# A change to a kernel

A Trainium2 kernel in raw Bass. Each change is traced through the code before it is run; then its result is given, and at the end why.

## The inputs

The reference program's inputs, by name, type and shape:

~~~text
L0_attn_a_x: float32 [4, 1024, 128]
L0_attn_a_wq: float32 [128, 128]
L0_attn_a_aq: float32 [16, 128]
L0_attn_a_bq: float32 [128, 16]
L0_attn_a_wk: float32 [128, 128]
L0_attn_a_ak: float32 [16, 128]
L0_attn_a_bk: float32 [128, 16]
L0_attn_a_wv: float32 [128, 128]
L0_attn_a_av: float32 [16, 128]
L0_attn_a_bv: float32 [128, 16]
L0_attn_a_wo: float32 [128, 128]
L0_attn_a_ao: float32 [16, 128]
L0_attn_a_bo: float32 [128, 16]
L0_attn_b_Wq: float32 [128, 128]
L0_attn_b_bq: float32 [128]
L0_attn_b_Wkd: float32 [128, 64]
L0_attn_b_bkd: float32 [64]
L0_attn_b_Wku: float32 [32, 256]
L0_attn_b_bku: float32 [256]
L0_attn_b_Wo: float32 [128, 128]
L0_attn_b_bo: float32 [128]
L0_ffn_router_w: float32 [8, 128]
L0_ffn_w1: float32 [8, 512, 128]
L0_ffn_w2: float32 [8, 128, 512]
~~~

## The kernel

This version passes the check below. Parts that the changes do not touch are left out, as marked.

~~~python
from contextlib import ExitStack
import concourse.bass as bass
from concourse import mybir
ALU = mybir.AluOpType
ACT = mybir.ActivationFunctionType
AX = mybir.AxisListType
F32 = mybir.dt.float32
BF16 = mybir.dt.bfloat16
U32 = mybir.dt.uint32
P = 128
D = 128
B = 4
S = 1024
NT = B * S
TILES = NT // P
H = 16
HD = D // H
EPS = 1e-5
NEG = -1e30
HG = 4
GROUPS = B * (H // HG)
QB = S // P
CH = 512
PARTS = 3
ROWS = PARTS * PARTS * HD
MROW = 96
VW = 32
# ... lines 28 to 33 stand in the diff
NDIAG = sum(j >= 4 * c for c, j in UNITS)
LAST = {c: max(u for u, (cc, _) in enumerate(UNITS) if cc == c) for c in (0, 1)}
PBUF = 4
LAG = 2
def unit_cols(u):
    c, j = UNITS[u]
# ... lines 40 to 45 left out
        first = min(keys, CH)
# ... lines 47 to 57 left out
RING = 3
# ... lines 59 to 63 left out
    order, s, done = [], 0, 0
# ... lines 65 to 73 left out
        mixed = sorted([(f, 0, n, a) for n, (f, a) in enumerate(zip(starts, atoms))]
                       + [((n + 0.5) / len(steps), 1, n, a) for n, a in enumerate(steps)])
        mixed = [a for *_, a in mixed]
# ... lines 77 to 87 left out
ORDER = plan()
# ... lines 89 to 97 left out
    return (len(START) if first else len(START) + PER_GROUP * g - 1), 0
def index_in_group(item, first, last=False):
    flat = [i for u in ORDER for i in u if i[0] in ("step", "max", "out") and not skipped(i[0], i[2], first, last)]
    return flat.index(item)
HALF_STEPS_AT = {f: index_in_group(("step", HALF_STEPS - 1, 0), f) for f in (True, False)}
def out_index(g, c, first, last):
# ... lines 104 to 110 stand in the diff
        stats = sb("stats", [P, TILES, 6], F32)
        mean = sb("mean", [P, TILES], F32)
        half = sb("half", [P, TILES], F32)
        sq = sb("sq", [P, TILES], F32)
        var = sb("var", [P, TILES], F32)
        std = sb("std", [P, TILES], F32)
        rstd = sb("rstd", [P, TILES], F32)
# ... lines 118 to 123 stand in the diff
            with dve.Fori(0, TILES // 4) as i:
                for t, k in ((4 * i, k) for k in range(4)):
                    nc.vector.bn_stats(stats[:, t + k, :], x[:, t + k, :]).then_inc(stats_done, 1)
            dve.wait_ge(stats_done, TILES)
            me, mo, ve, vo = (stats[:, :, k] for k in (1, 4, 2, 5))
            nc.vector.tensor_tensor(mean[:], me, mo, ALU.add).then_inc(small, 1)
# ... lines 130 to 147 left out
        def _(pe):
            for g in range(TILES // 4):
                pe.wait_ge(xn_ready, 4 * (g + 1))
                if g >= 2:
                    pe.wait_ge(copied, g - 1)
                for k in range(4):
                    last = nc.tensor.transpose(bank[g % 2][:, k * P:(k + 1) * P], xn[:, 4 * g + k, :],
                                               ident[:])
                last.then_inc(turned, 1)
        @block.scalar
        def _(act):
            act.wait_ge(small, 7)
            nc.scalar.activation(std[:], var[:], ACT.Sqrt).then_inc(std_done, 1)
            for g in range(TILES // 4):
# ... lines 162 to 168 stand in the diff
        sem = lambda n: ctx.enter_context(nc.semaphore(f"{tag}_{n}"))
        ps = lambda n: [ctx.enter_context(nc.psum_tensor(f"{tag}_{n}{i}", [P, CH], F32)) for i in range(2)]
        qk_bank, v_bank, l_bank = ps("qk"), ps("v"), ps("l")
        parts = [sb(f"parts{i}", [P, PARTS, CH], BF16) for i in range(2)]
# ... lines 173 to 180 stand in the diff
            for c in range(N):
                src = xnT[:, c * CH:(c + 1) * CH]
                if latent:
                    if c >= 2:
                        pe.wait_ge(l_done, c - 1)
                    nc.tensor.matmul(l_bank[c % 2][0:64, :], latent["wkd"][:], src, start=True,
# ... lines 187 to 206 left out
        def _(act):
            for c in range(N):
                if latent:
                    act.wait_ge(l_ready, c + 1)
                    if c >= 2:
                        act.wait_ge(v_ready, c - 1)
                    nc.scalar.activation(gl[c % 2][:], l_bank[c % 2][0:64, :], ACT.Gelu,
                                         bias=latent["bkd"][:, 0:1]).then_inc(l_done, 1)
                for s in range(2):
# ... lines 216 to 222 stand in the diff
                    else:
                        nc.scalar.activation(parts[n % 2][:, 0, :], qk_bank[n % 2][:], ACT.Identity,
                                             bias=b).then_inc(first_done, 1)
                    act.wait_ge(rest_done, n + 1)
                    nc.scalar.activation(parts[n % 2][:, 1, :], rest[n % 2][:], ACT.Copy).then_inc(second_done, 1)
        @block.vector
        def _(dve):
            for c in range(N):
# ... lines 231 to 240 left out
                seq, half = divmod(c, S // CH)
                groups = v_sb[:, seq * (H // HG):(seq + 1) * (H // HG), 4 * half:4 * half + 4, :]
                dst = groups.rearrange("p g k w -> p k g w")
# ... lines 244 to 249 left out
        def store(eng, c, s):
            seq, half = divmod(c, S // CH)
            n = ROWS if s == 0 else PARTS * HD
            for a in range(PARTS):
                for copy in range(STORES[s] // PARTS):
                    row = (a * (STORES[s] // PARTS) + copy) * HD
                    dst = bass.AP((q_dram, k_dram)[s].tensor, (seq * H * n + row) * S + half * CH,
# ... lines 257 to 259 left out
        def _(pool):
            for n in range(2 * N):
                c, s = divmod(n, 2)
                pool.wait_ge(second_done, n + 1)
                nc.gpsimd.tensor_tensor(parts[s][:, 2, :], rest[s][:], parts[s][:, 1, :],
                                        ALU.subtract).then_inc(third_done, 1)
# ... lines 266 to 279 stand in the diff
        ps = lambda n, s: ctx.enter_context(nc.psum_tensor(f"{tag}_{n}", s, F32))
        sem = lambda n: ctx.enter_context(nc.semaphore(f"{tag}_{n}"))
        qT = [sb(f"qT{i}", [P, 2, HG, CH], BF16) for i in range(2)]
        kT = [sb(f"kT{i}", [P, HG, S], BF16) for i in range(2)]
        v = [sb(f"v{i}", [P, QB, HG, VW], F32) for i in range(2)]
# ... lines 285 to 303 left out
        st_ready, exp_done, sel_done, pv_done = sem("st_ready"), sem("exp_done"), sem("sel_done"), sem("pv_done")
        o_copied, rec_done = sem("o_copied"), sem("rec_done")
        block = ctx.enter_context(nc.Block())
# ... lines 307 to 314 left out
        def _(sp):
            def load(g, par, half):
                done = (hi_loaded if half else lo_loaded)[par]
                cols = slice(half * CH, (half + 1) * CH)
                sp.dma_start(qT[par][0:ROWS, half, :, :],
                             bass.AP(q_dram.tensor, g * (HG * ROWS * S) + half * CH,
                                     [[S, ROWS], [ROWS * S, HG], [1, CH]])).then_inc(done, 16)
                n = PARTS * HD
                for a in range(PARTS):
                    sp.dma_start(kT[par][a * n:(a + 1) * n, :, cols],
                                 bass.AP(k_dram.tensor, g * (HG * n * S) + half * CH,
                                         [[S, n], [n * S, HG], [1, CH]])).then_inc(done, 16)
# ... lines 327 to 338 left out
            def step(g, par):
# ... lines 340 to 350 left out
            for g in (GROUPS - 2, GROUPS - 1):
                sp.wait_ge(m_cut, 2 * g + 2)
                send(g % 2, 1)
                if g == GROUPS - 2:
                    sp.wait_ge(m_cut, 2 * g + 3)
                    send(1, 0)
# ... lines 357 to 362 stand in the diff
            nc.gpsimd.memset(v[0][:, :, :, HD:HD + 1], 1.0).then_inc(zeroed, 1)
            nc.gpsimd.memset(v[1][:, :, :, HD:HD + 1], 1.0).then_inc(zeroed, 1)
            def values(g, par):
                nc.gpsimd.tensor_copy(v[par][:, :, :, 0:HD],
                                      v_sb[:, g, :, :].rearrange("p t (h d) -> p t h d", d=HD)).then_inc(v_set, 1)
            values(0, 0)
            fill = pool.alloc_register(f"{tag}_fill")
            pool.reg_mov(fill, 0)
            def body(g, nth, par, first, last):
                for u, (c, j) in enumerate(UNITS):
                    if u == 6 and not last:
                        if not first:
                            pool.wait_ge(pv_done, NU * g)
                        values(g + 1, 1 - par)
                    if j >= 4 * c:
                        pool.wait_ge(exp_done, 2 * NU * g + 2 * u + 2)
                        pool.reg_mul(fill, fill, 2)
                        diag = prob[u % PBUF][:, :, 0:P]
                        nc.gpsimd.affine_select(out=diag, in_=diag, compare_op=ALU.is_ge, fill=fill, base=0,
                                                pattern=[[0, HG], [1, P]], channel_multiplier=-1
                                                ).then_inc(sel_done, 1)
# ... lines 384 to 422 left out
                        last = nc.tensor.matmul(out[:, keys - P:keys], k["ident_bf"][:], k["mask"][:],
                                                start=False, stop=True, skip_group_check=True)
# ... lines 425 to 437 left out
                    last = nc.tensor.transpose(ring[bank][:, i * P:(i + 1) * P], oT[:, i * P:(i + 1) * P], k["ident"][:])
# ... lines 439 to 572 left out
def output_projection(nc, tag, ctx_sb, x, wo, bo, ident):
    N = TILES // 4
    with ExitStack() as ctx:
        sem = lambda n: ctx.enter_context(nc.semaphore(f"{tag}_{n}"))
        ps = lambda n: [ctx.enter_context(nc.psum_tensor(f"{tag}_{n}{i}", [P, CH], F32)) for i in range(2)]
        t_bank, o_bank = ps("t"), ps("o")
        cT = [ctx.enter_context(nc.sbuf_tensor(f"{tag}_cT{i}", [P, CH], F32)) for i in range(2)]
        rows = [ctx.enter_context(nc.sbuf_tensor(f"{tag}_rows{i}", [P, 4, D], F32)) for i in range(2)]
        gathered = sem("gathered")
        turned, copied, made, added, biased = sem("turned"), sem("copied"), sem("made"), sem("added"), sem("biased")
        block = ctx.enter_context(nc.Block())
# ... lines 584 to 604 left out
        def _(act):
            for n in range(N):
                act.wait_ge(turned, n + 1)
                if n >= 2:
                    act.wait_ge(made, n - 1)
                nc.scalar.activation(cT[n % 2][:], t_bank[n % 2][:], ACT.Copy).then_inc(copied, 1)
        @block.gpsimd
        def _(pool):
            for n in range(N):
                if n >= 2:
                    pool.wait_ge(turned, n - 1)
                seq, half = divmod(n, S // CH)
                groups = ctx_sb[:, seq * (H // HG):(seq + 1) * (H // HG), 4 * half:4 * half + 4, :]
                nc.gpsimd.tensor_copy(rows[n % 2][:].rearrange("p k (g w) -> p k g w", w=HG * HD),
                                      groups.rearrange("p g k w -> p k g w")).then_inc(gathered, 1)
                if bo is not None:
                    for t in range(4 * n, 4 * n + 4):
                        nc.gpsimd.tensor_tensor(x[:, t, :], x[:, t, :], bo[:], ALU.add).then_inc(biased, 1)
        @block.vector
        def _(dve):
            for n in range(N):
                dve.wait_ge(made, n + 1)
                if bo is not None:
                    dve.wait_ge(biased, 4 * n + 4)
# ... lines 629 to 659 stand in the diff
            for t in range(TILES):
                nc.vector.max(top[:, t, :], logits[:, t, :]).then_inc(tops, 1)
            dve.wait_ge(tops, TILES)
            for t in range(TILES):
# ... lines 664 to 757 stand in the diff
        x = sb("x", [P, TILES, D])
        xn = sb("xn", [P, TILES, D])
        xnT = sb("xnT", [P, NT])
# ... lines 761 to 768 stand in the diff
        wA = {n: sb(f"wA_{n}", [P, D]) for n in "qkvo"}
        lora_a = {n: sb(f"lora_a_{n}", [16, D]) for n in "qkvo"}
        lora_b = {n: sb(f"lora_b_{n}", [16, D]) for n in "qkvo"}
        b_wq, b_wo = sb("b_wq", [P, D]), sb("b_wo", [P, D])
        b_wkd, b_wku = sb("b_wkd", [P, 64]), sb("b_wku", [64, 2 * D])
        b_bq, b_bk, b_bkd = sb("b_bq", [P, 1]), sb("b_bk", [P, 1]), sb("b_bkd", [64, 1])
        b_bv, b_bo = sb("b_bv", [P, D]), sb("b_bo", [P, D])
# ... lines 776 to 785 stand in the diff
            def _(sp):
                n = 0
                for c in range(B):
                    sp.dma_start(x[:, c * QB:(c + 1) * QB, :],
                                 a["x"][c].rearrange("(t p) d -> p t d", p=P)).then_inc(x_in, 16)
                sp.wait_ge(x_in, 16 * (B + 13))
            @block.scalar
            def _(act):
# ... lines 794 to 801 left out
                for dst, src in ((router[:], a["router"]), (b_wq[:], a["b_wq"]), (b_wo[:], a["b_wo"]),
                                 (b_wkd[:], a["b_wkd"]), (b_wku[0:32, :], a["b_wku"]), (b_wku[32:64, :], a["b_wku"]),
                                 (b_bq[:], a["bq"].unsqueeze(1)), (b_bk[:], bias[0:D].unsqueeze(1)),
                                 (b_bkd[:], a["bkd"].unsqueeze(1)), (b_bv[:], bias[D:2 * D].partition_broadcast(P)),
                                 (b_bo[:], a["bo"].partition_broadcast(P))):
                    act.dma_start(dst, src).then_inc(x_in, 16)
                act.wait_ge(x_in, 16 * (B + 13))
            @block.gpsimd
# ... lines 810 to 823 stand in the diff
                pe.wait_ge(w_in, 16 * 12)
                for n, m in enumerate("qkvo"):
                    last = nc.tensor.matmul(bank[:, n, :], lora_a[m][:], lora_b[m][:], start=True, stop=True)
                last.then_inc(lora_done, 1)
            @block.vector
            def _(dve):
                dve.wait_ge(lora_done, 1)
                for n, m in enumerate("qkvo"):
# ... lines 832 to 853 stand in the diff
                for c in range(B):
                    sp.dma_start(out[c].rearrange("(t p) d -> p t d", p=P),
                                 x[:, c * QB:(c + 1) * QB, :]).then_inc(out_done, 16)
                sp.wait_ge(out_done, 16 * B)
def kernel(**inputs):
# ... lines 859 to 863 left out
    w1 = get("L0_ffn_w1")
    w2 = get("L0_ffn_w2")
# ... lines 866 to 870 left out
    arrays.update(
        w1=w1.transpose(2, 0, 1),
        w2=w2.reshape(w2.shape[0], w2.shape[1], 4, 128).transpose(3, 0, 2, 1),
        router=get("L0_ffn_router_w").T,
        b_wq=get("L0_attn_b_Wq"), b_wo=get("L0_attn_b_Wo"), b_wkd=get("L0_attn_b_Wkd"), b_wku=get("L0_attn_b_Wku"),
        bq=get("L0_attn_b_bq"), bkd=get("L0_attn_b_bkd"), bku=get("L0_attn_b_bku"), bo=get("L0_attn_b_bo"),
# ... lines 877 to 887 left out
~~~

## The check

Each version is built for the chip and then run in the instruction-level simulator with its race detector on. The run must end, and the outputs must be finite and agree with the reference within bounds. A version can fail by a data race, a semaphore race, a deadlock, NaN or inf, wrong values, a read of memory that it has not written, or a refusal by the build. The simulator fills memory that was never written with NaN and refuses most reads of bytes that still belong to an earlier tile.

## Change 1, to the kernel above

~~~diff
--- before.py
+++ after.py
@@ -28,6 +28,9 @@
 E_N = 8
 FF = 512
 FC = FF // P
+PAIRS = 2 * TILES
+UNROLL = 8
+XTILES = -(-((PAIRS * P + E_N * (P - 1)) // P) // UNROLL) * UNROLL
 UNITS = [(0, 0), (0, 3), (0, 2), (0, 1),
          (1, 0), (1, 1), (1, 2), (1, 3), (1, 7), (1, 6), (1, 5), (1, 4)]
 NU = len(UNITS)
@@ -104,7 +107,7 @@
     if c == 1:
         return ring_base(g + 1, False)[0] + index_in_group(("out", 1, 1), False, last)
     return ring_base(g, first)[0] + index_in_group(("out", 0, 0), first, last)
-def layer_norm(nc, tag, x, xn, xnT, ident):
+def layer_norm(nc, tag, x, xn, xnT, ident, spent):
     with ExitStack() as ctx:
         sb = lambda n, s, d: ctx.enter_context(nc.sbuf_tensor(f"{tag}_{n}", s, d))
         sem = lambda n: ctx.enter_context(nc.semaphore(f"{tag}_{n}"))
@@ -118,6 +121,7 @@
         bank = [ctx.enter_context(nc.psum_tensor(f"{tag}_bank{i}", [P, CH], F32)) for i in range(2)]
         stats_done, small, std_done = sem("stats_done"), sem("small"), sem("std_done")
         xn_ready, turned, copied = sem("xn_ready"), sem("turned"), sem("copied")
+        spent += [stats_done, small, std_done, xn_ready, turned, copied]
         block = ctx.enter_context(nc.Block())
         @block.vector
         def _(dve):
@@ -162,7 +166,7 @@
                 act.wait_ge(turned, g + 1)
                 nc.scalar.activation(xnT[:, g * CH:(g + 1) * CH], bank[g % 2][:], ACT.Copy).then_inc(copied, 1)
 STORES = (PARTS * PARTS, PARTS)
-def project(nc, tag, xnT, v_sb, q_dram, k_dram, wq, wk, wv, bq, bk, bv, latent):
+def project(nc, tag, xnT, v_sb, q_dram, k_dram, wq, wk, wv, bq, bk, bv, latent, k_stored, turn_no, spent):
     N = NT // CH
     with ExitStack() as ctx:
         sb = lambda n, s, d: ctx.enter_context(nc.sbuf_tensor(f"{tag}_{n}", s, d))
@@ -173,8 +177,9 @@
         rest = [sb(f"rest{i}", [P, CH], F32) for i in range(2)]
         gl = [sb(f"gl{i}", [64, CH], F32) for i in range(2)] if latent else None
         qk_ready, first_done, rest_done, second_done = sem("qk_ready"), sem("first"), sem("rest"), sem("second")
-        third_done, stored, v_ready, v_copied = sem("third"), [sem("stored0"), sem("stored1")], sem("v_ready"), sem("v_copied")
+        third_done, stored, v_ready, v_copied = sem("third"), [sem("stored0"), k_stored], sem("v_ready"), sem("v_copied")
         l_ready, l_done = sem("l_ready"), sem("l_done")
+        spent += [qk_ready, first_done, rest_done, second_done, third_done, stored[0], v_ready, v_copied, l_ready, l_done]
         block = ctx.enter_context(nc.Block())
         @block.tensor
         def _(pe):
@@ -216,7 +221,7 @@
                     n = 2 * c + s
                     act.wait_ge(qk_ready, n + 1)
                     if n >= 2:
-                        act.wait_ge(stored[s], 16 * STORES[s] * c)
+                        act.wait_ge(stored[s], 16 * STORES[s] * (c + (N * turn_no if s else 0)))
                     b = bk if s else bq
                     if b is None:
                         nc.scalar.activation(parts[n % 2][:, 0, :], qk_bank[n % 2][:], ACT.Copy).then_inc(first_done, 1)
@@ -266,14 +271,14 @@
                 if s:
                     pool.wait_ge(third_done, n + 1)
                     store(pool, c, 1)
-            pool.wait_ge(stored[1], 16 * STORES[1] * N)
+            pool.wait_ge(stored[1], 16 * STORES[1] * N * (turn_no + 1))
         @block.sync
         def _(sp):
             for c in range(N):
                 sp.wait_ge(third_done, 2 * c + 1)
                 store(sp, c, 0)
             sp.wait_ge(stored[0], 16 * STORES[0] * N)
-def attention(nc, tag, v_sb, ctx_sb, q_dram, k_dram, k):
+def attention(nc, tag, v_sb, ctx_sb, q_dram, k_dram, k, spent):
     SCALE = float(HD) ** -0.5
     with ExitStack() as ctx:
         sb = lambda n, s, d: ctx.enter_context(nc.sbuf_tensor(f"{tag}_{n}", s, d))
@@ -357,6 +362,9 @@
             sp.wait_ge(m_loaded, 2 * GROUPS * PARTS * 16)
         @block.gpsimd
         def _(pool):
+            for s in spent:
+                nc.gpsimd.sem_clear(s)
+            spent.clear()
             for i in range(2):
                 nc.gpsimd.memset(v[i][:], 0.0).then_inc(v_set, 1)
             pool.wait_ge(v_set, 2)
@@ -629,31 +637,79 @@
                 xs = x[:, 4 * n:4 * n + 4, :]
                 nc.vector.tensor_tensor(xs, o_bank[n % 2][:].rearrange("p (i d) -> p i d", d=D), xs,
                                         ALU.add).then_inc(added, 1)
-def route(nc, tag, xnT, router, comb, expert_no):
+def route(nc, tag, xn, xnT, xn_dram, router, k, gate, take, give, tile_expert):
     with ExitStack() as ctx:
-        sb = lambda n, s, d: ctx.enter_context(nc.sbuf_tensor(f"{tag}_{n}", s, d))
+        sb = lambda n, s, d=F32: ctx.enter_context(nc.sbuf_tensor(f"{tag}_{n}", s, d))
+        ps = lambda n, s: ctx.enter_context(nc.psum_tensor(f"{tag}_{n}", s, F32))
         sem = lambda n: ctx.enter_context(nc.semaphore(f"{tag}_{n}"))
-        bank = ctx.enter_context(nc.psum_tensor(f"{tag}_bank", [P, TILES, E_N], F32))
-        logits = sb("logits", [P, TILES, E_N], F32)
-        top = sb("top", [P, TILES, 8], F32)
+        bank = ps("bank", [P, TILES, E_N])
+        before = ps("before", [P, E_N, PAIRS])
+        total = ps("total", [P, E_N, PAIRS])
+        inverse = ps("inverse", [P, XTILES])
+        logits = sb("logits", [P, TILES, E_N])
+        top = sb("top", [P, TILES, 8])
         at = sb("at", [P, TILES, 8], U32)
-        atf = sb("atf", [P, TILES, 2], F32)
-        gate = sb("gate", [P, TILES, 2], F32)
-        den = sb("den", [P, TILES], F32)
-        hot = sb("hot", [P, 2, TILES, E_N], F32)
+        atf = sb("atf", [P, 2, TILES])
+        den = sb("den", [P, TILES])
+        hot = sb("hot", [P, E_N, PAIRS], BF16)
+        run = sb("run", [P, E_N, PAIRS])
+        pos = sb("pos", [P, E_N, PAIRS])
+        sel = sb("sel", [P, E_N, PAIRS])
+        count = sb("count", [P, E_N])
+        more = sb("more", [P, E_N, TILES])
+        ntile, end, shift = sb("ntile", [P, E_N]), sb("end", [P, E_N]), sb("shift", [P, E_N])
+        past = sb("past", [1, XTILES, E_N])
+        texp = sb("texp", [1, XTILES])
+        slot = sb("slot", [P, PAIRS], U32)
+        slot_tile_u, slot_row_u = sb("slot_tile_u", [P, PAIRS], U32), sb("slot_row_u", [P, PAIRS], U32)
+        slot_tile, slot_row = sb("slot_tile", [P, PAIRS]), sb("slot_row", [P, PAIRS])
+        NB = 4
+        row_hot = [sb(f"row_hot{i}", [P, P]) for i in range(NB)]
+        tile_hot = [sb(f"tile_hot{i}", [P, XTILES]) for i in range(NB)]
+        spare, pair0, wrap = sb("spare", [P, XTILES]), sb("pair0", [P, XTILES]), sb("wrap", [P, XTILES])
         made, got, tops, exp_done, small = sem("made"), sem("got"), sem("tops"), sem("exp_done"), sem("small")
+        hot_done, counted = sem("hot_done"), sem("counted")
+        placed = sem("placed")
+        rows_hot, tiles_hot, mixed = sem("rows_hot"), sem("tiles_hot"), sem("mixed")
+        xn_out = sem("xn_out")
         block = ctx.enter_context(nc.Block())
+        @block.sync
+        def _(sp):
+            for c in range(B):
+                sp.dma_start(xn_dram[c * S:(c + 1) * S, :].rearrange("(t p) d -> p t d", p=P),
+                             xn[:, c * QB:(c + 1) * QB, :]).then_inc(xn_out, 16)
+            sp.wait_ge(xn_out, 16 * B)
         @block.tensor
         def _(pe):
             for t in range(TILES):
                 last = nc.tensor.matmul(bank[:, t, :], xnT[:, t * P:(t + 1) * P], router, start=True, stop=True)
             last.then_inc(made, 1)
+            pe.wait_ge(hot_done, 1)
+            nc.tensor.matmul(before[:], k["earlier"][:], hot[:], start=True, stop=True).then_inc(counted, 1)
+            nc.tensor.matmul(total[:], k["all_ones"][:], hot[:], start=True, stop=True).then_inc(counted, 1)
+            for n in range(PAIRS):
+                pe.wait_ge(rows_hot, n + 1)
+                pe.wait_ge(tiles_hot, n + 1)
+                nc.tensor.matmul(inverse[:], row_hot[n % NB][:], tile_hot[n % NB][:], start=(n == 0),
+                                 stop=(n == PAIRS - 1)).then_inc(mixed, 1)
         @block.scalar
         def _(act):
             act.wait_ge(small, 1)
-            nc.scalar.activation(gate[:, :, 1], den[:], ACT.Exp).then_inc(exp_done, 1)
+            nc.scalar.activation(gate[:, 1, :], den[:], ACT.Exp).then_inc(exp_done, 1)
+        @block.gpsimd
+        def _(pool):
+            pool.wait_ge(placed, 2)
+            for n in range(PAIRS):
+                if n >= NB:
+                    pool.wait_ge(mixed, n - NB + 1)
+                nc.gpsimd.tensor_scalar(tile_hot[n % NB][:], k["count_up"][:, 0:XTILES], slot_tile[:, n:n + 1],
+                                        k["pair_no"][:, n:n + 1], ALU.is_equal, ALU.mult).then_inc(tiles_hot, 1)
         @block.vector
         def _(dve):
+            tick = [0]
+            def after(ins):
+                tick[0] += 1
+                ins.then_inc(small, 1)
             dve.wait_ge(made, 1)
             nc.vector.tensor_copy(logits[:], bank[:]).then_inc(got, 1)
             dve.wait_ge(got, 1)
@@ -664,94 +720,255 @@
                 nc.vector.max_index(at[:, t, :], top[:, t, :], logits[:, t, :]).then_inc(tops, 1)
             nc.vector.tensor_tensor(den[:], top[:, :, 1], top[:, :, 0], ALU.subtract).then_inc(small, 1)
             dve.wait_ge(tops, 2 * TILES)
-            nc.vector.tensor_copy(atf[:], at[:, :, 0:2]).then_inc(small, 1)
+            nc.vector.tensor_copy(atf[:].rearrange("p k t -> p t k"), at[:, :, 0:2]).then_inc(small, 1)
+            dve.wait_ge(small, 2)
+            nc.vector.tensor_tensor(hot[:], atf[:].rearrange("p k t -> p (k t)").unsqueeze(1).broadcast_to([P, E_N, PAIRS]),
+                                    k["count_up"][:, 0:E_N].unsqueeze(2).broadcast_to([P, E_N, PAIRS]),
+                                    ALU.is_equal).then_inc(hot_done, 1)
             dve.wait_ge(exp_done, 1)
-            nc.vector.tensor_scalar(den[:], gate[:, :, 1], 1.0, None, ALU.add).then_inc(small, 1)
+            nc.vector.tensor_scalar(den[:], gate[:, 1, :], 1.0, None, ALU.add).then_inc(small, 1)
             dve.wait_ge(small, 3)
-            nc.vector.reciprocal(gate[:, :, 0], den[:]).then_inc(small, 1)
+            nc.vector.reciprocal(gate[:, 0, :], den[:]).then_inc(small, 1)
             dve.wait_ge(small, 4)
-            nc.vector.tensor_tensor(gate[:, :, 1], gate[:, :, 1], gate[:, :, 0], ALU.mult).then_inc(small, 1)
-            for n in range(2):
-                nc.vector.tensor_tensor(hot[:, n, :, :], expert_no[:].unsqueeze(1).broadcast_to([P, TILES, E_N]),
-                                        atf[:, :, n:n + 1].broadcast_to([P, TILES, E_N]), ALU.is_equal).then_inc(small, 1)
+            nc.vector.tensor_tensor(gate[:, 1, :], gate[:, 1, :], gate[:, 0, :], ALU.mult).then_inc(small, 1)
+            dve.wait_ge(counted, 2)
+            flat = lambda m: m[:].rearrange("p e n -> p (e n)")
+            nc.vector.tensor_tensor_scan(flat(run), k["ones_row"][:], flat(total), 0.0, ALU.mult,
+                                         ALU.add).then_inc(small, 1)
+            dve.wait_ge(small, 6)
+            nc.vector.tensor_tensor(run[:], run[:], total[:], ALU.subtract).then_inc(small, 1)
             dve.wait_ge(small, 7)
-            for n in range(2):
-                nc.vector.tensor_tensor(hot[:, n, :, :], hot[:, n, :, :],
-                                        gate[:, :, n:n + 1].broadcast_to([P, TILES, E_N]), ALU.mult).then_inc(small, 1)
+            nc.vector.tensor_tensor(pos[:], run[:], before[:], ALU.add).then_inc(small, 1)
+            nc.vector.tensor_reduce(count[:], total[:], AX.X, ALU.add).then_inc(small, 1)
             dve.wait_ge(small, 9)
-            nc.vector.tensor_tensor(comb[:], hot[:, 0, :, :], hot[:, 1, :, :], ALU.add).then_inc(small, 1)
-def experts(nc, tag, x, xnT, comb, w1, w2):
-    N = NT // CH
+            nc.vector.tensor_tensor(more[:], count[:].unsqueeze(2).broadcast_to([P, E_N, TILES]),
+                                    k["by_tile"][:].unsqueeze(1).broadcast_to([P, E_N, TILES]),
+                                    ALU.is_gt).then_inc(small, 1)
+            dve.wait_ge(small, 10)
+            nc.vector.tensor_reduce(ntile[:], more[:], AX.X, ALU.add).then_inc(small, 1)
+            dve.wait_ge(small, 11)
+            nc.vector.tensor_tensor_scan(end[:], k["ones_row"][:, 0:E_N], ntile[:], 0.0, ALU.mult,
+                                         ALU.add).then_inc(small, 1)
+            dve.wait_ge(small, 12)
+            nc.vector.tensor_tensor(shift[:], end[:], ntile[:], ALU.subtract).then_inc(small, 1)
+            dve.wait_ge(small, 13)
+            nc.vector.scalar_tensor_tensor(out=shift[:], in0=shift[:], scalar=float(P), in1=run[:, :, 0],
+                                           op0=ALU.mult, op1=ALU.subtract).then_inc(small, 1)
+            dve.wait_ge(small, 14)
+            nc.vector.tensor_tensor(pos[:], pos[:], shift[:].unsqueeze(2).broadcast_to([P, E_N, PAIRS]),
+                                    ALU.add).then_inc(small, 1)
+            dve.wait_ge(small, 15)
+            nc.vector.tensor_tensor(sel[:], pos[:], hot[:], ALU.mult).then_inc(small, 1)
+            dve.wait_ge(small, 16)
+            nc.vector.tensor_reduce(slot_tile[:], sel[:].rearrange("p e n -> p n e"), AX.X, ALU.add).then_inc(small, 1)
+            dve.wait_ge(small, 17)
+            nc.vector.tensor_copy(slot[:], slot_tile[:]).then_inc(small, 1)
+            dve.wait_ge(small, 18)
+            nc.vector.tensor_scalar(slot_tile_u[:], slot[:], 7, None, ALU.logical_shift_right).then_inc(small, 1)
+            nc.vector.tensor_scalar(slot_row_u[:], slot[:], P - 1, None, ALU.bitwise_and).then_inc(small, 1)
+            dve.wait_ge(small, 20)
+            nc.vector.tensor_copy(slot_tile[:], slot_tile_u[:]).then_inc(placed, 1)
+            nc.vector.tensor_copy(slot_row[:], slot_row_u[:]).then_inc(placed, 1)
+            dve.wait_ge(placed, 2)
+            for n in range(PAIRS):
+                if n >= NB:
+                    dve.wait_ge(mixed, n - NB + 1)
+                nc.vector.tensor_scalar(row_hot[n % NB][:], k["count_up"][:], slot_row[:, n:n + 1], None,
+                                        ALU.is_equal).then_inc(rows_hot, 1)
+            nc.vector.tensor_tensor(past[:], k["count_up"][0:1, 0:XTILES].unsqueeze(2).broadcast_to([1, XTILES, E_N]),
+                                    end[0:1, :].unsqueeze(1).broadcast_to([1, XTILES, E_N]),
+                                    ALU.is_ge).then_inc(small, 1)
+            dve.wait_ge(small, 21)
+            nc.vector.tensor_reduce(texp[:], past[:], AX.X, ALU.add).then_inc(small, 1)
+            dve.wait_ge(small, 22)
+            nc.vector.tensor_scalar(tile_expert[:], texp[:], float(E_N - 1), None, ALU.min).then_inc(small, 1)
+            dve.wait_ge(mixed, PAIRS)
+            nc.vector.scalar_tensor_tensor(out=spare[:], in0=inverse[:], scalar=0.0, in1=k["spare_row"][:],
+                                           op0=ALU.is_equal, op1=ALU.mult).then_inc(small, 1)
+            nc.vector.tensor_scalar(pair0[:], inverse[:], -1.0, 0.0, ALU.add, ALU.max).then_inc(small, 1)
+            dve.wait_ge(small, 25)
+            nc.vector.scalar_tensor_tensor(out=give[:], in0=inverse[:], scalar=-1.0, in1=spare[:], op0=ALU.add,
+                                           op1=ALU.add).then_inc(small, 1)
+            nc.vector.tensor_scalar(wrap[:], pair0[:], float(NT), float(NT), ALU.is_ge, ALU.mult).then_inc(small, 1)
+            dve.wait_ge(small, 27)
+            nc.vector.tensor_tensor(take[:], pair0[:], wrap[:], ALU.subtract).then_inc(small, 1)
+def experts(nc, tag, xn_dram, y_dram, take, give, tile_expert, w1, w2, ident, gathered, put, turn_no):
+    XB, YB = len(gathered), len(put)
+    N = XTILES // UNROLL
+    G0, P0 = 2 * N * turn_no, N * turn_no
+    with ExitStack() as ctx:
+        sb = lambda n, s, d=F32: ctx.enter_context(nc.sbuf_tensor(f"{tag}_{n}", s, d))
+        sem = lambda n: ctx.enter_context(nc.semaphore(f"{tag}_{n}"))
+        ps = lambda n: [ctx.enter_context(nc.psum_tensor(f"{tag}_{n}{i}", [P, CH], F32)) for i in range(2)]
+        t_bank, h_bank, y_bank = ps("t"), ps("h"), ps("y")
+        xg = [sb(f"xg{i}", [P, D]) for i in range(XB)]
+        xT = [sb(f"xT{i}", [P, P]) for i in range(2)]
+        w1e = [sb(f"w1e{i}", [P, FF]) for i in range(2)]
+        hs = [sb(f"hs{i}", [P, FC, P]) for i in range(2)]
+        yo = [sb(f"yo{i}", [P, D]) for i in range(YB)]
+        take4 = [sb(f"take4_{i}", [P, 4], U32) for i in range(2)]
+        give4 = [sb(f"give4_{i}", [P, 4], U32) for i in range(2)]
+        indexed, turned, xT_ready, w_ready = sem("indexed"), sem("turned"), sem("xT_ready"), sem("w_ready")
+        passed = sem("passed")
+        h_made, h_ready, y_made, y_ready = sem("h_made"), sem("h_ready"), sem("y_made"), sem("y_ready")
+        block = ctx.enter_context(nc.Block())
+        @block.gpsimd
+        def _(pool):
+            def take_waits():
+                pool.sem_inc(passed, 1)
+            def gather(j, r):
+                t = UNROLL * j + r
+                if not (isinstance(j, int) and t < XB):
+                    pool.wait_ge(turned, t - XB + 1)
+                take_waits()
+                pool.indirect_dma_start(xg[r % XB][:], None, xn_dram,
+                                        bass.IndirectOffsetOnAxis(take4[r // 4][:, r % 4:r % 4 + 1], 0)
+                                        ).then_inc(gathered[r % XB], 16)
+            def scatter(j, r):
+                pool.wait_ge(y_ready, UNROLL * j + r + 1)
+                take_waits()
+                pool.indirect_dma_start(y_dram, bass.IndirectOffsetOnAxis(give4[r // 4][:, r % 4:r % 4 + 1], 0),
+                                        yo[r][:], None).then_inc(put[r], 16)
+            def give_index(j, half, first):
+                if not first:
+                    for r in range(4 * half, 4 * half + 4):
+                        pool.wait_ge(put[r], 16 * (j + P0))
+                    take_waits()
+                nc.gpsimd.tensor_copy(give4[half][:], give[:, bass.ds(UNROLL * j + 4 * half, 4)]).then_inc(indexed, 1)
+            def body(j, first, second):
+                for r in range(UNROLL):
+                    if r % 4 == 0:
+                        nc.gpsimd.tensor_copy(take4[r // 4][:], take[:, bass.ds(UNROLL * j + r, 4)]).then_inc(indexed, 1)
+                        if not first:
+                            give_index(j - 1, r // 4, second)
+                        pool.wait_ge(indexed, (r // 4 + 1) if first else 4 * j - 2 + 2 * (r // 4 + 1))
+                    gather(j, r)
+                    if not first:
+                        scatter(j - 1, r)
+            body(0, True, False)
+            body(1, False, True)
+            with pool.Fori(2, N) as j:
+                body(j, False, False)
+            for r in range(UNROLL):
+                if r % 4 == 0:
+                    give_index(N - 1, r // 4, False)
+                    pool.wait_ge(indexed, 4 * N - 2 + r // 4 + 1)
+                scatter(N - 1, r)
+            for r in range(UNROLL):
+                pool.wait_ge(put[r], 16 * (N + P0))
+        @block.tensor
+        def _(pe):
+            def turn(j, r):
+                t = UNROLL * j + r
+                if not (isinstance(j, int) and t < 2):
+                    pe.wait_ge(xT_ready, t - 1)
+                pe.wait_ge(gathered[r % XB], 16 * (2 * j + r // XB + 1 + G0))
+                nc.tensor.transpose(t_bank[r % 2][:, 0:P], xg[r % XB][:], ident[:]).then_inc(turned, 1)
+            def up(t, r):
+                pe.wait_ge(xT_ready, t + 1)
+                pe.wait_ge(w_ready, t + 1)
+                if not (isinstance(t, int) and t < 2):
+                    pe.wait_ge(h_ready, t - 1)
+                for f in range(FC):
+                    last = nc.tensor.matmul(h_bank[r % 2][:, f * P:(f + 1) * P], w1e[r % 2][:, f * P:(f + 1) * P],
+                                            xT[r % 2][:], start=True, stop=True)
+                last.then_inc(h_made, 1)
+            def down(t, r, e):
+                pe.wait_ge(h_ready, t + 1)
+                if not (isinstance(t, int) and t < 2):
+                    pe.wait_ge(y_ready, t - 1)
+                for f in range(FC):
+                    last = nc.tensor.matmul(y_bank[r % 2][:, 0:D], hs[r % 2][:, f, :], w2[:, bass.ds(e, 1), f, :],
+                                            start=(f == 0), stop=(f == FC - 1))
+                last.then_inc(y_made, 1)
+            def expert(t):
+                return pe.value_load(tile_expert[0:1, bass.ds(t, 1)], min_val=0, max_val=E_N - 1)
+            def body(j, first):
+                for r in range(UNROLL):
+                    t = UNROLL * j + r
+                    turn(j, r)
+                    if not (first and r < 1):
+                        up(t - 1, r - 1)
+                    if not (first and r < 2):
+                        down(t - 2, r, expert(t - 2))
+            body(0, True)
+            with pe.Fori(1, N) as j:
+                body(j, False)
+            up(XTILES - 1, 1)
+            down(XTILES - 2, 0, expert(XTILES - 2))
+            down(XTILES - 1, 1, expert(XTILES - 1))
+        @block.vector
+        def _(dve):
+            def body(j, first):
+                for r in range(UNROLL):
+                    t = UNROLL * j + r
+                    if not (first and r < 2):
+                        dve.wait_ge(h_made, t - 1)
+                    e = dve.value_load(tile_expert[0:1, bass.ds(t, 1)], min_val=0, max_val=E_N - 1)
+                    nc.vector.tensor_scalar(w1e[r % 2][:], w1[:, bass.ds(e, 1), :].rearrange("p e f -> p (e f)"), 1.0, None,
+                                            ALU.mult).then_inc(w_ready, 1)
+                    dve.wait_ge(turned, t + 1)
+                    nc.vector.tensor_copy(xT[r % 2][:], t_bank[r % 2][:, 0:P]).then_inc(xT_ready, 1)
+            body(0, True)
+            with dve.Fori(1, N) as j:
+                body(j, False)
+        @block.scalar
+        def _(act):
+            def gelu(t, r):
+                act.wait_ge(h_made, t + 1)
+                if not (isinstance(t, int) and t < 2):
+                    act.wait_ge(y_made, t - 1)
+                nc.scalar.activation(hs[r % 2][:].rearrange("p f s -> p (f s)"), h_bank[r % 2][:],
+                                     ACT.Gelu).then_inc(h_ready, 1)
+            def results(j, r, first):
+                act.wait_ge(y_made, UNROLL * j + r + 1)
+                if not first:
+                    act.wait_ge(put[r], 16 * (j + P0))
+                nc.scalar.activation(yo[r][:], y_bank[r % 2][:, 0:D], ACT.Copy).then_inc(y_ready, 1)
+            def body(j, first, second):
+                for r in range(UNROLL):
+                    gelu(UNROLL * j + r, r)
+                    if r:
+                        results(j, r - 1, first)
+                    elif not first:
+                        results(j - 1, UNROLL - 1, second)
+            body(0, True, False)
+            body(1, False, True)
+            with act.Fori(2, N) as j:
+                body(j, False, False)
+            results(N - 1, UNROLL - 1, False)
+def combine(nc, tag, x, gate, y_dram):
+    N, YB = TILES // 4, 3
     with ExitStack() as ctx:
         sem = lambda n: ctx.enter_context(nc.semaphore(f"{tag}_{n}"))
-        h_bank = [ctx.enter_context(nc.psum_tensor(f"{tag}_h{i}", [P, 2, CH], F32)) for i in range(2)]
-        y_bank = [ctx.enter_context(nc.psum_tensor(f"{tag}_y{i}", [P, CH], F32)) for i in range(2)]
-        hs = [ctx.enter_context(nc.sbuf_tensor(f"{tag}_hs{i}", [P, FC, CH], F32)) for i in range(2)]
-        xc = ctx.enter_context(nc.sbuf_tensor(f"{tag}_xc", [P, 4, D], F32))
-        cc = ctx.enter_context(nc.sbuf_tensor(f"{tag}_cc", [P, 4, E_N], F32))
-        h_ready, h_done, y_ready, y_done, got, put = (sem(n) for n in ("h_ready", "h_done", "y_ready", "y_done", "got", "put"))
+        y = [ctx.enter_context(nc.sbuf_tensor(f"{tag}_y{i}", [P, 2, 4, D], F32)) for i in range(YB)]
+        loaded, first_done, added = [sem(f"loaded{i}") for i in range(YB)], sem("first_done"), sem("added")
         block = ctx.enter_context(nc.Block())
-        @block.tensor
-        def _(pe):
-            def up(c, e, first):
-                for half in range(2):
-                    if not (first and e == 0):
-                        pe.wait_ge(h_done, 2 * E_N * c + 2 * e + half - 1)
-                    for f in range(2):
-                        ff = 2 * half + f
-                        last = nc.tensor.matmul(h_bank[half][:, f, :], w1[:, e, ff * P:(ff + 1) * P],
-                                                xnT[:, bass.ds(c * CH, CH)], start=True, stop=True)
-                    last.then_inc(h_ready, 1)
-            def down(c, e, first):
-                pe.wait_ge(h_done, 2 * E_N * c + 2 * e + 2)
-                if not (first and e < 2):
-                    pe.wait_ge(y_done, 4 * (E_N * c + e - 1))
-                for t in range(4):
-                    for ff in range(FC):
-                        last = nc.tensor.matmul(y_bank[e % 2][:, t * D:(t + 1) * D], hs[e % 2][:, ff, t * P:(t + 1) * P],
-                                                w2[:, e, ff, :], start=(ff == 0), stop=(ff == FC - 1))
-                last.then_inc(y_ready, 1)
-            def body(c, first):
-                for e in range(E_N):
-                    up(c, e, first)
-                    if e:
-                        down(c, e - 1, first)
-                down(c, E_N - 1, first)
-            body(0, True)
-            with pe.Fori(1, N) as c:
-                body(c, False)
+        def load(eng, k):
+            for c in range(N):
+                if c >= YB:
+                    eng.wait_ge(added, 4 * (c - YB + 1))
+                row = k * NT + c * 4 * P
+                eng.dma_start(y[c % YB][:, k, :, :],
+                              y_dram[row:row + 4 * P, :].rearrange("(t p) d -> p t d", p=P)).then_inc(loaded[c % YB], 16)
+        @block.sync
+        def _(sp):
+            load(sp, 0)
         @block.scalar
         def _(act):
-            def body(c, first):
-                for e in range(E_N):
-                    if not (first and e < 2):
-                        act.wait_ge(y_ready, E_N * c + e - 1)
-                    for half in range(2):
-                        act.wait_ge(h_ready, 2 * E_N * c + 2 * e + half + 1)
-                        nc.scalar.activation(hs[e % 2][:, 2 * half:2 * half + 2, :], h_bank[half][:],
-                                             ACT.Gelu).then_inc(h_done, 1)
-            body(0, True)
-            with act.Fori(1, N) as c:
-                body(c, False)
+            load(act, 1)
         @block.vector
         def _(dve):
-            def body(c):
-                nc.vector.tensor_copy(xc[:], x[:, bass.ds(4 * c, 4), :]).then_inc(got, 1)
-                nc.vector.tensor_copy(cc[:], comb[:, bass.ds(4 * c, 4), :]).then_inc(got, 1)
-                dve.wait_ge(got, 2 * c + 2)
-                for e in range(E_N):
-                    dve.wait_ge(y_ready, E_N * c + e + 1)
-                    if e:
-                        dve.wait_ge(y_done, 4 * (E_N * c + e))
-                    for t in range(4):
-                        nc.vector.scalar_tensor_tensor(out=xc[:, t, :], in0=y_bank[e % 2][:, t * D:(t + 1) * D],
-                                                       scalar=cc[:, t, e:e + 1], in1=xc[:, t, :], op0=ALU.mult,
-                                                       op1=ALU.add).then_inc(y_done, 1)
-                dve.wait_ge(y_done, 4 * E_N * (c + 1))
-                nc.vector.tensor_scalar(x[:, bass.ds(4 * c, 4), :], xc[:], 1.0, None, ALU.mult).then_inc(put, 1)
-                dve.wait_ge(put, c + 1)
-            with dve.Fori(0, N) as c:
-                body(c)
+            for c in range(N):
+                dve.wait_ge(loaded[c % YB], 32 * (c // YB + 1))
+                for k, done in ((0, first_done), (1, added)):
+                    if k:
+                        dve.wait_ge(first_done, 4 * (c + 1))
+                    for i in range(4):
+                        t = 4 * c + i
+                        nc.vector.scalar_tensor_tensor(out=x[:, t, :], in0=y[c % YB][:, k, i, :],
+                                                       scalar=gate[:, k, t:t + 1], in1=x[:, t, :], op0=ALU.mult,
+                                                       op1=ALU.add).then_inc(done, 1)
 def hybrid_block(nc, a, out):
     with ExitStack() as ctx:
         sb = lambda n, s, d=F32: ctx.enter_context(nc.sbuf_tensor(n, s, d))
@@ -761,8 +978,16 @@
         ident = sb("ident", [P, P])
         ident_bf = sb("ident_bf", [P, P], BF16)
         mask = sb("mask", [P, P], BF16)
-        expert_no = sb("expert_no", [P, E_N])
-        comb = sb("comb", [P, TILES, E_N])
+        earlier = sb("earlier", [P, P], BF16)
+        all_ones = sb("all_ones", [P, P], BF16)
+        count_up = sb("count_up", [P, P])
+        by_tile = sb("by_tile", [P, TILES])
+        pair_no = sb("pair_no", [P, PAIRS])
+        spare_row = sb("spare_row", [P, XTILES])
+        ones_row = sb("ones_row", [P, E_N * PAIRS])
+        gate = sb("gate", [P, 2, TILES])
+        take, give = sb("take", [P, XTILES], U32), sb("give", [P, XTILES], U32)
+        tile_expert = sb("tile_expert", [1, XTILES], mybir.dt.int32)
         w1 = sb("w1", [P, E_N, FF])
         w2 = sb("w2", [P, E_N, FC, D])
         router = sb("router", [P, E_N])
@@ -776,10 +1001,19 @@
         q_dram = nc.dram_tensor("q_parts", (B, H, ROWS, S), BF16).ap()
         k_dram = nc.dram_tensor("k_parts", (B, H, PARTS, HD, S), BF16).ap()
         by_group = xn[:].rearrange("p t d -> p (t d)").rearrange("p (g t w) -> p g t w", g=GROUPS, t=QB)
-        consts = {"ident": ident, "ident_bf": ident_bf, "mask": mask}
+        xn_dram = nc.dram_tensor("xn_rows", (NT, D), F32).ap()
+        y_dram = nc.dram_tensor("expert_rows", (2 * NT + XTILES * P, D), F32).ap()
+        k_stored = ctx.enter_context(nc.semaphore("k_stored"))
+        gathered = [ctx.enter_context(nc.semaphore(f"gathered{i}")) for i in range(4)]
+        put = [ctx.enter_context(nc.semaphore(f"put{i}")) for i in range(UNROLL)]
+        consts = {"ident": ident, "ident_bf": ident_bf, "mask": mask, "earlier": earlier, "all_ones": all_ones,
+                  "count_up": count_up, "by_tile": by_tile, "pair_no": pair_no, "spare_row": spare_row,
+                  "ones_row": ones_row}
         with ExitStack() as c2:
             sem = lambda n: c2.enter_context(nc.semaphore(n))
             x_in, w_in, c0, folded, lora_done = sem("x_in"), sem("w_in"), sem("c0"), sem("folded"), sem("lora_done")
+            c1 = sem("c1")
+            spent = [x_in, w_in, c0, c1, folded, lora_done]
             bank = c2.enter_context(nc.psum_tensor("fold", [P, 4, D], F32))
             block = c2.enter_context(nc.Block())
             @block.sync
@@ -810,14 +1044,22 @@
             def _(pool):
                 nc.gpsimd.memset(ident[:], 0.0)
                 nc.gpsimd.memset(mask[:], 0.0).then_inc(c0, 1)
-                nc.gpsimd.iota(expert_no[:], pattern=[[1, E_N]], base=0, channel_multiplier=0,
-                               allow_small_or_imprecise_dtypes=True).then_inc(c0, 1)
+                for dst, step, n, base, by_row in ((count_up, 1, P, 0, 0), (by_tile, P, TILES, 0, 0),
+                                                   (pair_no, P, PAIRS, 1, 1), (spare_row, P, XTILES, 2 * NT + 1, 1)):
+                    nc.gpsimd.iota(dst[:], pattern=[[step, n]], base=base, channel_multiplier=by_row,
+                                   allow_small_or_imprecise_dtypes=True).then_inc(c1, 1)
+                nc.gpsimd.memset(ones_row[:], 1.0).then_inc(c1, 1)
+                nc.gpsimd.memset(all_ones[:], 1.0).then_inc(c1, 1)
+                nc.gpsimd.memset(earlier[:], 1.0).then_inc(c1, 1)
+                pool.wait_ge(c1, 7)
+                nc.gpsimd.affine_select(out=earlier[:], in_=earlier[:], compare_op=ALU.is_gt, fill=0.0, base=0,
+                                        pattern=[[1, P]], channel_multiplier=-1).then_inc(c1, 1)
                 pool.wait_ge(c0, 1)
                 nc.gpsimd.affine_select(out=ident[:], in_=ident[:], compare_op=ALU.not_equal, fill=1.0, base=0,
                                         pattern=[[-1, P]], channel_multiplier=1).then_inc(c0, 1)
                 nc.gpsimd.affine_select(out=mask[:], in_=mask[:], compare_op=ALU.is_ge, fill=NEG, base=0,
                                         pattern=[[-1, P]], channel_multiplier=1).then_inc(c0, 1)
-                pool.wait_ge(c0, 4)
+                pool.wait_ge(c0, 3)
                 nc.gpsimd.tensor_copy(ident_bf[:], ident[:]).then_inc(c0, 1)
             @block.tensor
             def _(pe):
@@ -832,22 +1074,24 @@
                     nc.vector.scalar_tensor_tensor(out=wA[m][:], in0=bank[:, n, :], scalar=1.0 / 16, in1=wA[m][:],
                                                    op0=ALU.mult, op1=ALU.add).then_inc(folded, 1)
         with nc.sbuf_tensor("v_sb", [P, GROUPS, QB, HG * HD], F32) as v_sb:
-            layer_norm(nc, "ln1", x, xn, xnT, ident)
-            project(nc, "pa", xnT, v_sb, q_dram, k_dram, wA["q"][:], wA["k"][:], wA["v"][:], None, None, None, None)
-            attention(nc, "aa", v_sb, by_group, q_dram, k_dram, consts)
+            layer_norm(nc, "ln1", x, xn, xnT, ident, spent)
+            project(nc, "pa", xnT, v_sb, q_dram, k_dram, wA["q"][:], wA["k"][:], wA["v"][:], None, None, None, None, k_stored, 0, spent)
+            attention(nc, "aa", v_sb, by_group, q_dram, k_dram, consts, spent)
             output_projection(nc, "oa", by_group, x, wA["o"][:], None, ident)
-        layer_norm(nc, "ln2", x, xn, xnT, ident)
-        route(nc, "ra", xnT, router[:], comb, expert_no)
-        experts(nc, "ea", x, xnT, comb, w1, w2)
+        layer_norm(nc, "ln2", x, xn, xnT, ident, spent)
+        route(nc, "ra", xn, xnT, xn_dram, router[:], consts, gate, take, give, tile_expert)
+        experts(nc, "ea", xn_dram, y_dram, take, give, tile_expert, w1, w2, ident, gathered, put, 0)
+        combine(nc, "cea", x, gate, y_dram)
         with nc.sbuf_tensor("v_sb2", [P, GROUPS, QB, HG * HD], F32) as v_sb:
-            layer_norm(nc, "ln3", x, xn, xnT, ident)
+            layer_norm(nc, "ln3", x, xn, xnT, ident, spent)
             project(nc, "pb", xnT, v_sb, q_dram, k_dram, b_wq[:], b_wku[:, 0:D], b_wku[:, D:2 * D],
-                    b_bq[:, 0:1], b_bk[:, 0:1], b_bv, {"wkd": b_wkd, "bkd": b_bkd})
-            attention(nc, "ab", v_sb, by_group, q_dram, k_dram, consts)
+                    b_bq[:, 0:1], b_bk[:, 0:1], b_bv, {"wkd": b_wkd, "bkd": b_bkd}, k_stored, 1, spent)
+            attention(nc, "ab", v_sb, by_group, q_dram, k_dram, consts, spent)
             output_projection(nc, "ob", by_group, x, b_wo[:], b_bo, ident)
-        layer_norm(nc, "ln4", x, xn, xnT, ident)
-        route(nc, "rb", xnT, router[:], comb, expert_no)
-        experts(nc, "eb", x, xnT, comb, w1, w2)
+        layer_norm(nc, "ln4", x, xn, xnT, ident, spent)
+        route(nc, "rb", xn, xnT, xn_dram, router[:], consts, gate, take, give, tile_expert)
+        experts(nc, "eb", xn_dram, y_dram, take, give, tile_expert, w1, w2, ident, gathered, put, 1)
+        combine(nc, "ceb", x, gate, y_dram)
         with nc.semaphore("out_done") as out_done, nc.Block() as block:
             @block.sync
             def _(sp):
~~~

### Trace

1. Hunks, in order.
- Constants `PAIRS`, `UNROLL`, `XTILES`.
- `layer_norm`, `project`: append their semaphores to `spent`; `stored[1]` becomes `k_stored`, offset by `turn_no`.
- `attention`: gpsimd clears `spent` first.
- `route`: rewritten to give every token-expert pair a slot; PSUM `bank`, `before`, `total`, `inverse`; outputs `gate`, `take`, `give`, `tile_expert`; `xn` goes to `xn_dram`.
- `experts`: a loop over 72 tiles with indirect gathers and scatters.
- `combine`: new; adds weighted rows of `y_dram` to `x`.
- `hybrid_block`: constants, DRAM tensors, long-lived semaphores, `c1`, calls.

2. Constants. PAIRS = 64. (8192 + 8*127)//128 = 9208//128 = 71, rounded up to 72, so XTILES = 72 and N = 9. Eight experts with rounding fill at most 71 tiles, so 72 hold every pair.

3. `k_stored`. Each c adds 3 DMAs of 16, N = 8 trips, 384 per turn. In turn 1 ACT waits 48*(c+8) before rewriting `parts[1]`; only 8+c stores can have been issued then, since the store of c follows that ACT write. The threshold means all landed. The final wait, 384*(turn_no+1), agrees.

4. Do the clears hit a live semaphore? `spent` holds those of finished stacks: the fold, ln1 and pa for `aa`; ln2, ln3 and pb for `ab`. The clears come in a later Block than any listed wait, and `stored[0]` was waited to its full count by SP. The semaphores incremented by gpsimd DMAs (`k_stored`, `gathered`, `put`) are not in the list. If an allocator handed a number freed by ln1 to `attention`, the clear would hurt; the allocator is not shown. No printed line shows such a reuse, so this stays a residual risk.

5. Fold constants. `c1`: four iotas and three memsets make 7, matched by `pool.wait_ge(c1, 7)`, then `earlier` is selected in place. `c0`: mask memset 1, two selects to 3, matching the new `wait_ge(c0, 3)`. `earlier[p, m]` keeps 1 where m - p > 0. `pair_no` = 1 + p + 128n; `spare_row` = 8193 + p + 128j.

6. `route`, `small` counted on DVE: den 1, atf 2, den+1 3, reciprocal 4, gate 5, scan 6, subtract 7, pos 8, count 9, more 10, ntile 11, end 12, shift 13, shift 14, pos 15, sel 16, slot_tile 17, slot 18, shift/and 19 and 20, past 21, texp 22, tile_expert 23, spare 24, pair0 25, give 26, wrap 27, take 28. Each wait is at the count of the producer it needs: 7 before `pos`, 9 before `more`, 25 before `give`, 27 before `take`. DVE read-after-write is thus always under a semaphore, as the Trainium skill's "VectorE: DVE Perf Modes" requires.

7. `route`, values. `before` counts earlier partitions with the same (e, n); `total` is the column sum on every partition. The scan over the flat (e, n) order minus `total` is an exclusive prefix. Adding 128*(end-ntile) - run[:,:,0] moves each expert to its tile start. `more` has 32 thresholds, and an expert gets at most 4096 tokens, i.e. 32 tiles: enough. Shift 7 and AND 127 split the slot.

8. `inverse`: 64 fp32 matmuls, start only at n = 0, out [P,72], each used slot receiving one pair+1 and others zero. `give` = pair, or 8192+p+128j for an empty slot, below 8192+9216 rows and never repeated. `take` = pair modulo 4096, or 0. Buffers: DVE and Pool wait `mixed` n-3 before reusing slot n%4; at n = 4 that is 1, the matmul that read slot 0. PE waits for both n+1 counts. No DVE instruction has two PSUM tensor inputs (`run`+`before`, `inverse`+`spare`). GpSimd touches only SBUF. `slot_tile` is rewritten after wait 20, past its last reader at 18.

9. PSUM space in `route`: 1 KiB, 2 KiB, 2 KiB, 288 B. Would `before` straddle a bank at offset 1024? Only if the allocator packs by bytes; the code does not say. Left as a build risk.

10. `xn_dram`: SP waits `16 * B` before the Block ends, so the later gathers read landed rows of all 4096 tokens.

11. `experts`, Pool. `indexed`: body 0 gives 1, 2; body 1 take 3, give 4, wait 4-2+2 = 4; half 1 waits 6; body 2 waits 8. After body 8 it is 34; the tail waits 35 and 36. All agree. Can `take4[0]` be overwritten under gathers 0..3? `gather(0, 7)` already waited turned >= 4, and each transpose waited its `gathered`, so those DMAs landed. `take4[1]` in body 1 follows gather t = 11, which waited turned 8. `give4` rewrites wait `put[r]` >= 16*(j+P0), i.e. trip j-1 landed; the first time nothing was outstanding.

12. Slots: xg t%4 rewritten after turned t-3, the transpose of t-4. One gather per `gathered` semaphore and one scatter per `put[r]` is outstanding, so no count is filled by another DMA. Per turn each `gathered` gets 18 completions = 2N = G0 and each `put` gets 9 = P0: the turn offsets agree.

13. PE, DVE, ACT. turn(t) waits xT_ready t-1: copy t-2 has left that bank. DVE at t waits h_made t-1: up(t-2) finished with `w1e` and `xT`. up(t) waits h_ready t-1; gelu(t) waits y_made t-1, the down(t-2) that read the same `hs`; down(t) waits y_ready t-1. results(j, r) waits the scatter of the previous trip. Parities: down(t-2, r) matches tile t-2; the epilogue uses 71→1, 70→0. The four `start=True` matmuls per h bank write disjoint columns without accumulation, so clearing bits loses nothing.

14. Deadlock? Pool t = 8: gather(8) needs turned 5, then scatter 0 needs y_ready 1, available once PE passes t = 2. At t = 15, scatter 7 needs down(7), at PE trip 9, whose gather was issued long before. ACT gelu(8) before results(7) needs up(8) at trip 9, which does not need results(7). Tail: up(71), down(70), down(71) feed results(71). The loop drains.

15. Operands. `w2[:, bass.ds(e, 1), f, :]` keeps a size-1 dimension, [P,1,D] against [P,D]; the element counts agree, the builder's check is not printed. Registers from `value_load`: 16 sites per engine per turn; allocation is unseen.

16. Scatters of several tiles are in flight into `y_dram` together; their rows are disjoint by step 8. A detector treating each as the whole tensor would object, but the code gives no evidence.

17. `combine`: both loads of chunk c add 32 to `loaded[c%3]`; reuse waits added 4*(c-2), the third-previous chunk consumed. k = 1 waits first_done 4(c+1) before updating `x`. Row k*4096+512c+128i+p fits `pair_no`, and all 8192 rows are written. `gate[:, k, t]` fits.

18. SBUF: resident growth is about 4 KiB, chiefly `ones_row` at 2 KiB, less `comb`; the attention total is left out.

19. Weighing: every semaphore count and index closes. What remains is builder behaviour: PSUM placement, the semaphore clears, registers, the size-1 dimension. The riskiest new access is the indirect scatter into `y_dram`; distinct rows from `spare_row` and the `put[r]` waits close it. The forecast is that it passes.

Verdict before the run: it passes the check (chance of passing: 70 in 100).

### Result

The version passed the check.

## Why change 1 passed

A near version failed with a semaphore race:

~~~text
SemaphoreRace: Pool (I-7306) drains, which waits for semaphore $100 k_stored to reach 768, the software DGE's count for the DMAs it queued on it, but the semaphore is at 384 after being decremented or cleared without a dma_reset: on hardware Pool is still waiting (dma_reset the semaphore before clearing it).
~~~

From that version to this one (the hunks that bear on the fault; one other is left out):

~~~diff
--- before.py
+++ after.py
@@ -167,5 +167,5 @@
                 nc.scalar.activation(xnT[:, g * CH:(g + 1) * CH], bank[g % 2][:], ACT.Copy).then_inc(copied, 1)
 STORES = (PARTS * PARTS, PARTS)
-def project(nc, tag, xnT, v_sb, q_dram, k_dram, wq, wk, wv, bq, bk, bv, latent, k_stored, spent):
+def project(nc, tag, xnT, v_sb, q_dram, k_dram, wq, wk, wv, bq, bk, bv, latent, k_stored, turn_no, spent):
     N = NT // CH
     with ExitStack() as ctx:
@@ -180,5 +180,5 @@
         third_done, stored, v_ready, v_copied = sem("third"), [sem("stored0"), k_stored], sem("v_ready"), sem("v_copied")
         l_ready, l_done = sem("l_ready"), sem("l_done")
-        spent += [qk_ready, first_done, rest_done, second_done, third_done, *stored, v_ready, v_copied, l_ready, l_done]
+        spent += [qk_ready, first_done, rest_done, second_done, third_done, stored[0], v_ready, v_copied, l_ready, l_done]
         block = ctx.enter_context(nc.Block())
         @block.tensor
@@ -222,5 +222,5 @@
                     act.wait_ge(qk_ready, n + 1)
                     if n >= 2:
-                        act.wait_ge(stored[s], 16 * STORES[s] * c)
+                        act.wait_ge(stored[s], 16 * STORES[s] * (c + (N * turn_no if s else 0)))
                     b = bk if s else bq
                     if b is None:
@@ -272,5 +272,5 @@
                     pool.wait_ge(third_done, n + 1)
                     store(pool, c, 1)
-            pool.wait_ge(stored[1], 16 * STORES[1] * N)
+            pool.wait_ge(stored[1], 16 * STORES[1] * N * (turn_no + 1))
         @block.sync
         def _(sp):
@@ -793,7 +793,8 @@
             dve.wait_ge(small, 27)
             nc.vector.tensor_tensor(take[:], pair0[:], wrap[:], ALU.subtract).then_inc(small, 1)
-def experts(nc, tag, xn_dram, y_dram, take, give, tile_expert, w1, w2, ident, gathered, put, spent):
+def experts(nc, tag, xn_dram, y_dram, take, give, tile_expert, w1, w2, ident, gathered, put, turn_no):
     XB, YB = len(gathered), len(put)
-    spent += [*gathered, *put]
+    N = XTILES // UNROLL
+    G0, P0 = 2 * N * turn_no, N * turn_no
     with ExitStack() as ctx:
         sb = lambda n, s, d=F32: ctx.enter_context(nc.sbuf_tensor(f"{tag}_{n}", s, d))
@@ -833,5 +833,5 @@
                 if not first:
                     for r in range(4 * half, 4 * half + 4):
-                        pool.wait_ge(put[r], 16 * j)
+                        pool.wait_ge(put[r], 16 * (j + P0))
                     take_waits()
                 nc.gpsimd.tensor_copy(give4[half][:], give[:, bass.ds(UNROLL * j + 4 * half, 4)]).then_inc(indexed, 1)
@@ -856,5 +856,5 @@
                 scatter(N - 1, r)
             for r in range(UNROLL):
-                pool.wait_ge(put[r], 16 * N)
+                pool.wait_ge(put[r], 16 * (N + P0))
         @block.tensor
         def _(pe):
@@ -863,5 +863,5 @@
                 if not (isinstance(j, int) and t < 2):
                     pe.wait_ge(xT_ready, t - 1)
-                pe.wait_ge(gathered[r % XB], 16 * (2 * j + r // XB + 1))
+                pe.wait_ge(gathered[r % XB], 16 * (2 * j + r // XB + 1 + G0))
                 nc.tensor.transpose(t_bank[r % 2][:, 0:P], xg[r % XB][:], ident[:]).then_inc(turned, 1)
             def up(t, r):
@@ -924,5 +924,5 @@
                 act.wait_ge(y_made, UNROLL * j + r + 1)
                 if not first:
-                    act.wait_ge(put[r], 16 * j)
+                    act.wait_ge(put[r], 16 * (j + P0))
                 nc.scalar.activation(yo[r][:], y_bank[r % 2][:, 0:D], ACT.Copy).then_inc(y_ready, 1)
             def body(j, first, second):
@@ -1076,20 +1076,20 @@
         with nc.sbuf_tensor("v_sb", [P, GROUPS, QB, HG * HD], F32) as v_sb:
             layer_norm(nc, "ln1", x, xn, xnT, ident, spent)
-            project(nc, "pa", xnT, v_sb, q_dram, k_dram, wA["q"][:], wA["k"][:], wA["v"][:], None, None, None, None, k_stored, spent)
+            project(nc, "pa", xnT, v_sb, q_dram, k_dram, wA["q"][:], wA["k"][:], wA["v"][:], None, None, None, None, k_stored, 0, spent)
             attention(nc, "aa", v_sb, by_group, q_dram, k_dram, consts, spent)
             output_projection(nc, "oa", by_group, x, wA["o"][:], None, ident)
         layer_norm(nc, "ln2", x, xn, xnT, ident, spent)
         route(nc, "ra", xn, xnT, xn_dram, router[:], consts, gate, take, give, tile_expert)
-        experts(nc, "ea", xn_dram, y_dram, take, give, tile_expert, w1, w2, ident, gathered, put, spent)
+        experts(nc, "ea", xn_dram, y_dram, take, give, tile_expert, w1, w2, ident, gathered, put, 0)
         combine(nc, "cea", x, gate, y_dram)
         with nc.sbuf_tensor("v_sb2", [P, GROUPS, QB, HG * HD], F32) as v_sb:
             layer_norm(nc, "ln3", x, xn, xnT, ident, spent)
             project(nc, "pb", xnT, v_sb, q_dram, k_dram, b_wq[:], b_wku[:, 0:D], b_wku[:, D:2 * D],
-                    b_bq[:, 0:1], b_bk[:, 0:1], b_bv, {"wkd": b_wkd, "bkd": b_bkd}, k_stored, spent)
+                    b_bq[:, 0:1], b_bk[:, 0:1], b_bv, {"wkd": b_wkd, "bkd": b_bkd}, k_stored, 1, spent)
             attention(nc, "ab", v_sb, by_group, q_dram, k_dram, consts, spent)
             output_projection(nc, "ob", by_group, x, b_wo[:], b_bo, ident)
         layer_norm(nc, "ln4", x, xn, xnT, ident, spent)
         route(nc, "rb", xn, xnT, xn_dram, router[:], consts, gate, take, give, tile_expert)
-        experts(nc, "eb", xn_dram, y_dram, take, give, tile_expert, w1, w2, ident, gathered, put, spent)
+        experts(nc, "eb", xn_dram, y_dram, take, give, tile_expert, w1, w2, ident, gathered, put, 1)
         combine(nc, "ceb", x, gate, y_dram)
         with nc.semaphore("out_done") as out_done, nc.Block() as block:
~~~

The easiest place to break was a semaphore that Pool-issued DMAs increment and that lives through both turns. `attention` clears everything in `spent` with `nc.gpsimd.sem_clear(s)`. In the near version `*stored` put `k_stored` into that list, and both turns waited for the plain `16 * STORES[1] * N` = 16*3*8 = 384.

After turn 0 the semaphore stood at 384 and was cleared; turn 1 took it to 384 again. The message says the software DGE's own count for the DMAs queued on it was 768, so on hardware Pool is still waiting. The rule comes from the message: such a semaphore must not be cleared without a `dma_reset`.

Here `spent` takes only `stored[0]`, which SP's stores increment. `k_stored` is allocated once in `hybrid_block` and keeps rising: the final wait is `16 * STORES[1] * N * (turn_no + 1)`, 384 then 768, and ACT's wait adds `N * turn_no`.

The same edit drops `spent += [*gathered, *put]` and adds `G0` and `P0`, 18 and 9 completions per turn. The run stopped at `k_stored`, so a failure at `gathered` or `put` was not run.

The trace in hindsight. The forecast was right. Steps 3, 4 and 12 decided it: `k_stored`, `gathered` and `put` stay out of `spent`, and their waits carry the turn offsets. Recounted: 384 and 768 for `k_stored`, 18 and 9 completions, `indexed` 34 then 35 and 36, `small` to 28. Step 4 noted that Pool's DMA semaphores are not cleared, but never gave the reason, the software DGE's own count. Steps 4, 9 and 15 left semaphore reuse, PSUM placement, registers and the size-1 dimension to unseen builder behaviour, and step 18 left out the attention total. The result settles those for this build and for the simulator, as well as step 16's doubt about the detector.

To carry over. When a change clears semaphores for reuse, check which of them Pool-issued DMAs increment: keep those out of the clear (the message's other way is a `dma_reset` first), and offset every wait on them by the earlier turns' total.
